# Graph message-passing layer: edge MLP, scatter-sum, node update, normalisation

A Trainium2 kernel in raw Bass, and a series of changes to it. Each change is traced through the code, then its result is given.

The kernel first computes per-node terms on the Tensor engine and stores them to DRAM, then walks the edges in groups of 1024, eight tiles of 128. For each group the Pool queue gathers x rows into one of 12 `edge_in` slots, the Vector engine writes one-hot columns and the Scalar engine writes edge attributes; the Tensor engine transposes the slot and runs the two edge layers in the alternating banks `z_ps[v % 2]`. The Vector engine reduces the messages to `pair`, the Tensor engine sums them into a 48-node window in `agg_ps`, and the Vector engine adds that window into `sums`. Lots of finished nodes are updated, normalised and stored between groups, and a separate path serves inputs that the flag marks as general. Counting semaphores order the queues against each other; `done(0, v)`, which is `v + 1`, names group `v` on most of them.

## The inputs

The reference program's inputs, by name, type and shape:

~~~text
x: float32 [12500, 64]
src: int32 [400000]
dst: int32 [400000]
edge_attr_16: float32 [400000, 16]
L0_gnn_W1: float32 [144, 64]
L0_gnn_b1: float32 [64]
L0_gnn_W2: float32 [64, 64]
L0_gnn_b2: float32 [64]
L0_gnn_W3: float32 [128, 64]
L0_gnn_b3: float32 [64]
~~~

## The kernel

This version passes the check below. Parts that the changes do not touch are left out, as marked.

~~~python
import concourse.bass as bass
import concourse.mybir as mybir
from contextlib import ExitStack
def gnn_layer(nc, x, src, dst, edge_attr, W1, b1, W2, b2, W3, b3, out):
    F32, I32, F32R = mybir.dt.float32, mybir.dt.int32, mybir.dt.float32r
    ALU, ACT, AX = mybir.AluOpType, mybir.ActivationFunctionType, mybir.AxisListType
    P = 128
    N, H = x.shape
    E, D = edge_attr.shape
    T = 8
    HT = T // 2
    G = P * T
    FULL = E // G
    TT = (E - FULL * G) // P
    assert 0 < TT < T and E == FULL * G + TT * P and 2 * H == P and T * D == P
    NG = FULL + 1
    WIN = P - H - D
    LASTW = N - WIN
    IOTA, KEYS = slice(WIN, 2 * WIN), slice(2 * WIN, 2 * WIN + P)
    UPD = slice(KEYS.stop, HT * P)
    OH, XS, EA = slice(0, WIN), slice(WIN, WIN + H), slice(WIN + H, P)
    NT = -(-N // P)
    NPAD = NT * P
    N0 = (NT - 1) * P
    NREM = N - N0
    EPS = 1e-5
    C = HT * P
    B = 24
    BODIES = FULL // B
    S = 12
    CH = 8
    RING = 3
    NW = 6
    LEAD = 4
    CHUNKS = FULL // CH
    EARLY, BANKS_A_SLOT = 4, 7
    assert B % S == 0 and B == CH * RING and B % NW == 0 and FULL - CHUNKS * CH < CH - 1 and FULL > BODIES * B
    LT = B * G * N // (E * P)
    LN = LT * P
    PER_GROUP = LN // B
    LOTS = BODIES - 1
    LAST_T = NT - LOTS * LT
    SETTLED = 4
    LOT_READ, LOT_SUM, LOT_SILU, LOT_MEAN, LOT_SQ, LOT_STD, LOT_NORM, LOT_STORE = 8, (9, 10), 12, 12, 13, 21, 22, 23
    LOT_LOAD = 2
    LH = LT // 2
    assert LN % B == 0 and LT % 2 == 0 and LAST_T == T and LT < T and SETTLED <= LOT_READ - 2
    QF = FULL // P
    QR = FULL - QF * P
    Q = QF + 1
    PER_BODY = 22
    PICKED = T - 1
    PARTS = 2
    ROW_SETS = 3
    HB = C // H
    ROUNDS = 2
    PICK_BANKS = 3
    PLACES = ROUNDS * HB
    SETS = -(-NT // PLACES)
    PIECES = [(r, c) for r in range(ROUNDS) for c in range(SETS) if c * PLACES + r * HB < NT]
    NP = len(PIECES)
    FIRST = 3
    ROW_MASK, PLACE_SHIFT = P - 1, (PLACES - 1).bit_length()
    PLACE_MASK = P * (PLACES - 1)
    SET_MASK = P * ((1 << (SETS - 1).bit_length()) - 1)
    assert 1 << PLACE_SHIFT == PLACES and (SET_MASK + P) * PLACES > NPAD and SETS * P <= 1024
    def spot(piece):
        return FIRST + piece * B // (PER_BODY * NP)
    def ended(n, r):
        return n * NP + max(j for j, (of, _) in enumerate(PIECES) if of == r)
    PICKS = 0
    while spot(ended(PICKS, ROUNDS - 1)) + LEAD + 1 < FULL:
        PICKS += 1
    BEGUN = [spot(n * NP) for n in range(PICKS)]
    TARGET = [spot(ended(n, ROUNDS - 1)) + LEAD + 1 for n in range(PICKS)]
    PICK_OF = {g: n for n, g in enumerate(TARGET)}
    assert len(set(BEGUN)) == len(PICK_OF) == PICKS and all(e - NP * (ROW_SETS - 1) < n * NP for n in range(PICKS)
                                                            for e in [ended(n, ROUNDS - 1)])
    KEYS_IN, ROWS_IN = ({b - back: n for n, b in enumerate(BEGUN)} for back in (2, 2))
    FIND_IN = {BEGUN[n] - 3: TARGET[n] // CH for n in range(PICKS) if n == 0 or TARGET[n - 1] // CH < TARGET[n] // CH}
    HALF_STEP = PER_BODY * NP // (2 * B)
    def read_in(n, r):
        e = ended(n, r)
        return spot(e) - (e < HALF_STEP or spot(e - HALF_STEP) < spot(e))
    READ_IN = {}
    for n in range(PICKS):
        for r in range(ROUNDS):
            READ_IN.setdefault(read_in(n, r), []).append((n, r))
    def ended_by(g, n, r):
        return spot(ended(n, r)) <= g
    def picked(g):
        return g in PICK_OF
    def tiles_of(g):
        return TT if g == FULL else T - picked(g)
    def rows_landed(k, v):
        def upto(g):
            return sum(tiles_of(h) for h in range(g % S, g + 1, S))
        return 16 * upto(k * B + v)
    ctx = ExitStack()
    with ctx:
        def sb(name, shape, dt=F32):
            return ctx.enter_context(nc.sbuf_tensor(name, shape, dt))
        def pb(name, banks=()):
            return ctx.enter_context(nc.psum_tensor(name, [P, *banks, C], F32))
        def sem(name):
            return ctx.enter_context(nc.semaphore(name))
        node_d = nc.dram_tensor("node_terms", [NPAD, 2 * H], F32, kind="Internal").ap()
# ... lines 108 to 117 left out
        X_AT, X_END = Q * G, Q * G + NT * H
        X_MID = (X_AT + X_END) // 2
        CHECKED = 5 + 3 * (Q + 1)
        CASTS = 12
# ... lines 122 to 127 left out
        w_node = sb("w_node", [P, 2, 2, H])
        b_node = sb("b_node", [P, 2, H])
        w2_bd = sb("w2_bd", [P, P])
        w3a = sb("w3a", [P, H])
        b1_col = sb("b1_col", [P, 1])
        b2_rep = sb("b2_rep", [P, H])
        base_bc = sb("base_bc", [P, Q * P])
        base_i = sb("base_i", [1, Q * P], I32)
        no_node = sb("no_node", [P, T], I32)
        hi = sb("hi", [P, Q])
        lo = sb("lo", [P, Q])
        base_g = sb("base_g", [P, Q])
        base_diag = sb("base_diag", [P, Q, P])
        early = sb("early", [P, Q])
# ... lines 142 to 192 left out
        s_nodec = sem("node_terms_copied")
        s_noded = [sem("node_terms_stored0"), sem("node_terms_stored1")]
        s_clear = sem("sums_cleared")
        s_src = [sem(f"src_loaded{q}") for q in range(RING)]
        s_dst = [sem(f"dst_loaded{q}") for q in range(RING)]
        s_ea = [sem(f"ea_loaded{q}") for q in range(RING)]
        s_tail = sem("tail_src_loaded")
        s_tail_dst = sem("tail_dst_loaded")
        s_tail_ea = sem("tail_ea_loaded")
        s_win = [sem(f"window_loaded{w}") for w in range(NW)]
        s_xg = [sem(f"x_gathered{s}") for s in range(S)]
        s_eac = sem("ea_placed")
        s_rel = sem("dst_rel_made")
        s_oh = sem("onehot_made")
        s_in_T = sem("edge_in_transposed")
        s_in_c = sem("edge_in_copied")
        s_z1 = sem("z1_done")
        s_h = sem("h_done")
        s_z2 = sem("z2_done")
        s_biased = sem("z2_biased")
        s_msg = sem("messages_done")
        s_cut = sem("tail_cut")
        s_every = sem("tiles_summed")
        s_masked = sem("messages_masked")
        s_other = sem("second_node_summed")
        s_pair = sem("pair_made")
# ... lines 219 to 245 left out
            def __init__(self, of):
                self.term, self.x = sem(f"{of}_term_loaded"), sem(f"{of}_x_loaded")
                self.read, self.summed, self.z3 = sem(f"{of}_read"), sem(f"{of}_summed"), sem(f"{of}_z3_done")
                self.upd, self.res, self.tot = sem(f"{of}_update_done"), sem(f"{of}_residual_added"), sem(f"{of}_features_summed")
                self.cen, self.sq, self.sqr = sem(f"{of}_centred"), sem(f"{of}_squared"), sem(f"{of}_squares_summed")
                self.var, self.std, self.rstd = sem(f"{of}_variance_done"), sem(f"{of}_std_done"), sem(f"{of}_rstd_done")
                self.norm, self.out = sem(f"{of}_normalised"), sem(f"{of}_stored")
# ... lines 253 to 255 left out
        ANY = 2
        SRC, DST = 0, 1
        REST = CHUNKS * CH
# ... lines 259 to 271 left out
        BANKS = [(k, min(k + HT, NT)) for k in range(0, NT, HT)]
        assert all((b - a) % 2 == 0 for a, b in BANKS)
        staged = [h_T[:, :], lot_T[:, 0:C]]
        node_v = node_d.rearrange("(k p) c -> p k c", p=P)
        def row(w):
            return w.rearrange("(a n) -> a n", a=1)
        def column(w):
            return w.rearrange("(n a) -> n a", a=1)
        msg_all = msg[:, :, :, :].rearrange("p c a f -> p (c a f)")
        def done(k, v):
            return k * B + (v + 1)
        def ring(v):
            return v // CH % RING, v % CH
        def loaded(k, v):
            return k * 16 + 16 * (v // B + 1)
        @block.sync
        def _(sp):
            def load_chunk(c, q):
                sp.dma_start(src_i[:, q, :, :], src_c[c]).then_inc(s_src[q], 16)
                sp.dma_start(dst_i[:, q, :, :], dst_c[c]).then_inc(s_dst[q], 16)
                sp.dma_start(ea[:, q, :, :], ea_c[c]).then_inc(s_ea[q], 16)
            def load_rest(q):
                many = FULL - REST
                sp.dma_start(src_i[:, q, 0:many, :], src_r).then_inc(s_src[q], 16)
                sp.dma_start(dst_i[:, q, 0:many, :], dst_r).then_inc(s_dst[q], 16)
                sp.dma_start(ea[:, q, 0:many, :], ea_r).then_inc(s_ea[q], 16)
                sp.dma_start(src_i[:, q, many, 0:TT], src_t).then_inc(s_tail, 16)
                sp.dma_start(dst_i[:, q, many, 0:TT], dst_t).then_inc(s_tail_dst, 16)
                sp.dma_start(dst_i[:, q, many, TT:T], no_node[:, TT:T]).then_inc(s_tail_dst, 16)
                sp.dma_start(ea[:, q, many, 0:TT * D], ea_t).then_inc(s_tail_ea, 16)
            sp.dma_start(src_i[:, 0, :, :], src_c[0]).then_inc(s_src[0], 16)
            sp.dma_start(dst_g[:, 0:QF, :],
                         dst[0:QF * P * G].rearrange("(q p e) -> p q e", p=P, e=G)).then_inc(s_dst_g, 16)
            sp.wait_ge(s_zeroed, 1)
            sp.dma_start(dst_g[0:QR, QF, :],
                         dst[QF * P * G:FULL * G].rearrange("(p e) -> p e", e=G)).then_inc(s_dst_g, 16)
            sp.dma_start(dst_g[QR:QR + 1, QF, 0:TT * P], row(dst[FULL * G:E])).then_inc(s_dst_g, 16)
            sp.dma_start(dst_g[QR:QR + 1, QF, TT * P:G],
                         row(dst[FULL * G:FULL * G + G - TT * P])).then_inc(s_dst_g, 16)
            sp.dma_start(tail_dst[:, :], dst_t).then_inc(s_dst_g, 16)
            sp.dma_start(xs[:, 0:NT - 1, :],
# ... lines 313 to 327 left out
            def load_window(g, w):
                at = sp.value_load(base_i[0:1, bass.ds(g, 1)], min_val=0, max_val=LASTW)
                sp.dma_start(w_in[OH, w, :], node_d[bass.ds(at, WIN), 0:H]).then_inc(s_win[w], 16)
            def load_lot(n, b):
                sp.wait_ge(lots.out, n * 16 + 16)
                sp.dma_start(y[:, 0:LT, :], x[bass.ds(b * LN, LN), :].rearrange("(k p) f -> p k f", p=P)).then_inc(lots.x, 16)
                sp.dma_start(term[:, 0:LT, :],
                             node_d[bass.ds(b * LN, LN), H:2 * H].rearrange("(k p) f -> p k f", p=P)).then_inc(lots.term, 16)
            def store_lot(n, b):
                sp.wait_ge(lots.norm, n + 1)
                sp.dma_start(out[bass.ds(b * LN, LN), :].rearrange("(k p) f -> p k f", p=P), y[:, 0:LT, :]).then_inc(lots.out, 16)
            def body(k, with_lot=True, last=False):
                for u in range(B):
                    sp.wait_ge(s_z1, done(k, u))
                    load_window(k * B + (u + NW), u % NW)
                    if with_lot and u == LOT_LOAD:
                        load_lot(k - 1, k - 1)
                    if u % CH == CH - 1:
                        if not last:
                            load_chunk(k * RING + (RING + u // CH), u // CH)
                        elif u < CH:
                            load_rest(u // CH)
                    if with_lot and u == LOT_STORE:
                        store_lot(k - 1, k - 1)
            def redo(first):
                with sp.Fori(0, LOTS) as b:
                    load_lot(b + first, b)
                    store_lot(b + first, b)
                sp.wait_ge(lots.out, 16 * (first + LOTS + 1))
            for n in range(2):
                sp.wait_ge(s_noded[n], 16 * len(BANKS[n::2]))
            with sp.If(general == 0):
                for g in range(NW):
# ... lines 361 to 378 left out
                def load_any(g):
                    sp.dma_start(src_i[:, 0, 0, :], src_v[g]).then_inc(a_load, 16)
                    sp.dma_start(dst_i[:, 0, 0, :], dst_v[g]).then_inc(a_load, 16)
                    sp.dma_start(ea[:, 0, 0, :], ea_v[g]).then_inc(a_load, 16)
# ... lines 383 to 402 left out
        def _(pool):
            nc.gpsimd.memset(ident[:], 0.0).then_inc(s_ident, 1)
            pool.wait_ge(s_ident, 1)
            nc.gpsimd.affine_select(out=ident[:], in_=ident[:], compare_op=ALU.not_equal, fill=1.0, base=0,
                                    pattern=[[-1, P]], channel_multiplier=1).then_inc(s_ident, 1)
            nc.gpsimd.iota(iota[:], pattern=[[1, P]], base=0, channel_multiplier=0,
                           allow_small_or_imprecise_dtypes=True).then_inc(s_const, 1)
            nc.gpsimd.iota(early[:], pattern=[[P * PER_GROUP, Q]], base=-PER_GROUP * SETTLED, channel_multiplier=PER_GROUP,
                           allow_small_or_imprecise_dtypes=True).then_inc(s_const, 1)
            nc.gpsimd.iota(key_of[:], pattern=[[P, SETS]], base=0, channel_multiplier=1,
                           allow_small_or_imprecise_dtypes=True).then_inc(s_const, 1)
            nc.gpsimd.iota(place_of[:], pattern=[[P, PLACES]], base=0, channel_multiplier=0,
                           allow_small_or_imprecise_dtypes=True).then_inc(s_const, 1)
            def gather(indices, to_slot, tiles, arrived):
                for t in range(tiles):
                    pool.indirect_dma_start(
                        out=edge_in[:, to_slot, t, XS], out_offset=None, in_=x[:, :],
                        in_offset=bass.IndirectOffsetOnAxis(ap=indices[:, t:t + 1], axis=0),
                    ).then_inc(arrived, 16)
            def fill(k, v, tiles):
                q, column_of = ring(v)
                if column_of == 0:
                    pool.wait_ge(s_src[q], loaded(k, v))
                    pool.nop(nofuse=True)
                gather(src_i[:, q, column_of, :], v % S, tiles, s_xg[v % S])
            for g in range(S):
                if g >= EARLY:
                    pool.wait_ge(s_node, min(len(BANKS), (g - EARLY) * BANKS_A_SLOT + 5))
                fill(0, g, tiles_of(g))
            pool.wait_ge(s_flag, 1)
            general = pool.value_load(flags_i[0:1, 0:1], min_val=0, max_val=1)
            with pool.If(general == 0):
                def refill(k, v, tiles):
                    pool.wait_ge(s_in_T, done(k, v - S))
                    pool.nop(nofuse=True)
                    fill(k, v, tiles)
                for g in range(S, FULL):
                    refill(0, g, tiles_of(g))
                pool.wait_ge(s_in_T, FULL - S + 1)
                pool.wait_ge(s_tail, 16)
                gather(src_i[:, ring(FULL)[0], FULL % CH, :], FULL % S, TT, s_xg[FULL % S])
            with pool.Else():
                def gather_both(tiles):
                    gather(src_i[:, 0, 0, :], SRC, tiles, a_gath[SRC])
                    gather(dst_i[:, 0, 0, :], DST, tiles, a_gath[DST])
                with pool.Fori(0, FULL) as g:
                    pool.wait_ge(a_load, g * 48 + 48)
                    pool.nop(nofuse=True)
                    gather_both(T)
                pool.wait_ge(a_load, FULL * 48 + 48)
                gather_both(TT)
        @block.scalar
        def _(act):
# ... lines 456 to 468 left out
            def cast(n):
                a, b = BANKS[n]
                nc.scalar.copy(parts[:, 0, a:b, :], xs[:, a:b, :]).then_inc(s_cast, 1)
# ... lines 472 to 474 left out
            for n, (a, b) in enumerate(BANKS):
                act.wait_ge(s_xT, n + 1)
                if n >= 2:
                    act.wait_ge(s_node, n - 1)
                nc.scalar.copy(in_T[:, n % 2, 0:(b - a) * H], in_ps[:, n % 2, 0:(b - a) * H]).then_inc(s_xTc, 1)
                if n + CASTS < len(BANKS):
                    cast(n + CASTS)
                elif n == len(BANKS) - CASTS:
                    act.wait_ge(s_chk, CHECKED)
                    nc.scalar.copy(sums[:, 0:X_AT], zero_col[:, :].to_broadcast([P, X_AT]))
                elif n == len(BANKS) - CASTS + 4:
                    nc.scalar.copy(sums[:, X_END:NPAD], zero_col[:, :].to_broadcast([P, NPAD - X_END])).then_inc(s_clear, 1)
            act.wait_ge(s_split, len(BANKS))
            nc.scalar.copy(sums[:, X_AT:X_MID], zero_col[:, :].to_broadcast([P, X_MID - X_AT])).then_inc(s_clear, 1)
            def place_ea(k, v, tail=False):
                q, column_of = ring(v)
                act.wait_ge(s_ea[q], loaded(k, v))
                if tail:
                    act.wait_ge(s_tail_ea, 16)
                nc.scalar.copy(edge_in[:, v % S, :, EA],
                               ea[:, q, column_of, :].rearrange("p (t d) -> p t d", d=D)).then_inc(s_eac, 1)
            def copy_inputs(k, v):
                act.wait_ge(s_in_T, done(k, v))
                nc.scalar.copy(in_T[:, :, :], in_ps[:, :, :]).then_inc(s_in_c, 1)
            def first_silu(k, v):
                act.wait_ge(s_z1, done(k, v))
                nc.scalar.activation(h_T[:, :], z_ps[v % 2][:, :], ACT.Silu, bias=b1_col[:, :]).then_inc(s_h, 1)
            def second_silu(k, v):
                act.wait_ge(s_biased, done(k, v))
                nc.scalar.activation(z_ps[v % 2][:, :], z_ps[v % 2][:, :], ACT.Silu, bias=zero_col[:, :]).then_inc(s_msg, 1)
            act.wait_ge(s_flag, 1)
            general = act.value_load(flags_i[0:1, 0:1], min_val=0, max_val=1)
            late = act.value_load(flags_i[1:2, 0:1], min_val=0, max_val=1)
            def read_lot(n, b):
                nc.scalar.copy(lot_T[:, :], sums[:, bass.ds(b * LN, LN)]).then_inc(lots.read, 1)
            def update(of, n, m):
                act.wait_ge(of.summed, n * 2 + 2)
                nc.scalar.activation(term[:, 0:m, :], term[:, 0:m, :], ACT.Silu, bias=zero_col[:, :]).then_inc(of.upd, 1)
            def deviation(of, n, m):
                act.wait_ge(of.var, n + 1)
                nc.scalar.activation(rstd[:, 0:m], var[:, 0:m], ACT.Sqrt).then_inc(of.std, 1)
                nc.scalar.activation(tables[:, :], zero_col[:, :], ACT.Silu, bias=zero_col[:, :])
            def step(g):
                k, u = g // B, g % B
                with_lot = 0 < k < BODIES
                second_silu(0, g)
                first_silu(0, g + 1)
                if g + 2 <= FULL:
                    copy_inputs(0, g + 2)
                if g + LEAD <= FULL:
                    place_ea(0, g + LEAD, tail=g + LEAD == FULL)
                if with_lot and u == LOT_READ:
                    act.wait_ge(s_added, done(0, g - 2))
                    read_lot(k - 1, k - 1)
                if with_lot and u == LOT_SILU:
                    update(lots, k - 1, LT)
                if with_lot and u == LOT_STD:
                    deviation(lots, k - 1, LT)
            def redo(first):
                with act.Fori(0, LOTS) as b:
                    act.wait_ge(s_sums, 1)
                    read_lot(b + first, b)
                    update(lots, b + first, LT)
                    deviation(lots, b + first, LT)
            with act.If(general == 0):
                for g in range(LEAD):
                    place_ea(0, g)
                copy_inputs(0, 0)
                first_silu(0, 0)
                copy_inputs(0, 1)
                for g in range(FULL):
                    step(g)
                second_silu(0, FULL)
                with act.If(late == 1):
                    redo(LOTS)
            with act.Else():
                def any_group(g, loaded_to, tiles):
                    act.wait_ge(a_load, loaded_to)
                    nc.scalar.copy(edge_in[:, SRC, 0:tiles, EA],
                                   ea[:, 0, 0, 0:tiles * D].rearrange("p (t d) -> p t d", d=D)).then_inc(a_eac, 1)
                    act.wait_ge(a_z1, g + 1)
                    nc.scalar.activation(h_T[:, :], z1_ps[:, :], ACT.Silu, bias=b1_col[:, :]).then_inc(a_h, 1)
                    act.wait_ge(a_biased, g + 1)
                    nc.scalar.activation(msg_all, msg_all, ACT.Silu, bias=zero_col[:, :]).then_inc(a_msg, 1)
                act.wait_ge(a_clear, 1)
                with act.Fori(0, FULL) as g:
                    any_group(g, g * 48 + 48, T)
# ... lines 562 to 566 left out
        def _(dve):
            steps = [0]
            def step_of(ins):
                ins.then_inc(s_chk, 1)
                steps[0] += 1
                dve.wait_ge(s_chk, steps[0])
# ... lines 573 to 604 left out
            def most_changes(dst_of, n, to, out_of):
                rows = dst_of.shape[1]
                changed = to[:, 0:rows * (n - 1)].rearrange("p (r t) -> p r t", t=n - 1)
                many = to[:, rows * (n - 1):rows * n]
                step_of(nc.vector.tensor_tensor(changed, dst_of[:, :, 1:n], dst_of[:, :, 0:n - 1], ALU.not_equal))
                step_of(nc.vector.tensor_reduce(many, changed, AX.X, ALU.add))
                step_of(nc.vector.tensor_reduce(out_of, many, AX.X, ALU.max))
# ... lines 612 to 626 left out
            for n, (a, b) in enumerate(BANKS):
# ... lines 628 to 633 left out
                nc.vector.tensor_add(staged[n % 2][:, 0:(b - a) * P].rearrange("p (k c) -> p k c", c=P),
                                     pick_ps[n % 2][:, 0:(b - a) * P].rearrange("p (k c) -> p k c", c=P),
                                     b_node[:, :, :].rearrange("p a f -> p (a f)").unsqueeze(1).to_broadcast([P, b - a, P])
                                     ).then_inc(s_nodec, 1)
            dve.wait_ge(s_split, len(BANKS))
            nc.vector.memset(sums[:, X_MID:X_END], 0.0).then_inc(s_clear, 1)
            def window_start(g):
                return dve.value_load(base_i[0:1, bass.ds(g, 1)], min_val=0, max_val=LASTW)
            def prepare(k, v, tail=False):
                q, column_of = ring(v)
                c = v // CH
                if column_of == 0:
                    n = FULL - REST + 1 if v == REST else CH
                    dve.wait_ge(s_dst[q], loaded(k, v))
                    if v == REST:
                        dve.wait_ge(s_tail_dst, 16 * 2)
                    nc.vector.tensor_tensor(dst_rel[:, c % 2, 0:n, :], dst_i[:, q, 0:n, :],
                                            base_bc[:, v:v + n].unsqueeze(2).to_broadcast([P, n, T]), ALU.subtract).then_inc(s_rel, 1)
                    dve.wait_ge(s_rel, c + 1)
                    nc.vector.tensor_tensor(beyond[:, c % 2, 0:n, :], dst_rel[:, c % 2, 0:n, :],
                                            dst_rel[:, c % 2, 0:n, 0:1].to_broadcast([P, n, T]), ALU.not_equal).then_inc(s_beyond, 1)
                nc.vector.tensor_tensor(
                    edge_in[:, v % S, :, OH], agg_ps[:, IOTA].unsqueeze(1).to_broadcast([P, T, WIN]),
                    dst_rel[:, c % 2, column_of, :].unsqueeze(2).to_broadcast([P, T, WIN]), ALU.is_equal).then_inc(s_oh, 1)
            def bias_z2():
                return nc.vector.tensor_add(msg[:, :, :, :].rearrange("p c a f -> p (c a) f"),
                                            z2_ps[:, :].rearrange("p (k f) -> p k f", f=H),
                                            b2_rep[:, :].unsqueeze(1).to_broadcast([P, T, H]))
            def add_bias(k, v):
                dve.wait_ge(s_z2, done(k, v))
                z2 = z_ps[v % 2][:, :].rearrange("p (k f) -> p k f", f=H)
                nc.vector.tensor_add(z2, z2, b2_rep[:, :].unsqueeze(1).to_broadcast([P, T, H])).then_inc(s_biased, 1)
            def pair_messages(k, v, tail=False):
                dve.wait_ge(s_msg, done(k, v))
                if tail:
                    for tile in range(TT, T):
                        at = tile % HT * P + tile // HT * H
                        ins = nc.vector.memset(z_ps[v % 2][:, at:at + H], 0.0)
                    ins.then_inc(s_cut, 1)
                    dve.wait_ge(s_cut, 1)
                nc.vector.tensor_reduce(every[:, :], z_ps[v % 2][:, :].rearrange("p (k f) -> p f k", f=H),
                                        AX.X, ALU.add).then_inc(s_every, 1)
                dve.wait_ge(s_every, done(k, v))
                dve.wait_ge(s_beyond, v // CH + 1)
                messages = z_ps[v % 2][:, :].rearrange("p (c a f) -> p c a f", a=2, f=H)
                nc.vector.tensor_mul(messages, messages,
                                     beyond[:, v // CH % 2, v % CH, :].rearrange("p (a c) -> p c a", a=2).unsqueeze(3).to_broadcast([P, HT, 2, H])
                                     ).then_inc(s_masked, 1)
                dve.wait_ge(s_masked, done(k, v))
                nc.vector.tensor_reduce(pair[:, v % 2, 1, :], z_ps[v % 2][:, :].rearrange("p (k f) -> p f k", f=H),
                                        AX.X, ALU.add).then_inc(s_other, 1)
                dve.wait_ge(s_other, done(k, v))
                nc.vector.tensor_sub(pair[:, v % 2, 0, :], every[:, :], pair[:, v % 2, 1, :]).then_inc(s_pair, 1)
            def add_messages(k, v):
                at = window_start(k * B + v)
                if v == 0:
                    dve.wait_ge(s_clear, 3)
                dve.wait_ge(s_agg, done(k, v))
                window = sums[:, bass.ds(at, WIN)]
                nc.vector.tensor_add(window, window, agg_ps[:, OH]).then_inc(s_added, 1)
            def find_rows(c):
                q = c % RING
                dve.wait_ge(s_src[q], 16 * (c // RING + 1))
                of = src_i[:, q, :, PICKED]
                nc.vector.tensor_scalar(find_i[:, 0, :], of, ROW_MASK, None, ALU.bitwise_and).then_inc(s_find, 1)
                nc.vector.tensor_scalar(find_i[:, 1, :], of, PLACE_SHIFT, SET_MASK, ALU.logical_shift_right,
                                        ALU.bitwise_and).then_inc(s_find, 1)
                nc.vector.tensor_scalar(find_i[:, 2, :], of, PLACE_MASK, None, ALU.bitwise_and).then_inc(s_find, 1)
                dve.wait_ge(s_find, (c - TARGET[0] // CH) * 3 + 3)
                nc.vector.tensor_tensor(find_key[:, c % 2, :], find_i[:, 0, :], find_i[:, 1, :], ALU.add).then_inc(s_found, 1)
                nc.vector.tensor_copy(find_place[:, :], find_i[:, 2, :]).then_inc(s_found, 1)
                dve.wait_ge(s_found, (c - TARGET[0] // CH) * 2 + 2)
                for r in range(ROUNDS):
                    nc.vector.tensor_tensor(hot_place[r][:, c % 2, :, :],
                                            place_of[:, r * HB:r * HB + HB].unsqueeze(1).to_broadcast([P, CH, HB]),
                                            find_place[:, :].unsqueeze(2).to_broadcast([P, CH, HB]), ALU.is_equal)
            def make_rows(n):
                dve.wait_ge(s_keys, n + 1)
                nc.vector.tensor_tensor(rows_T[:, n % ROW_SETS, :, :], agg_ps[:, KEYS].unsqueeze(1).to_broadcast([P, SETS, P]),
                                        key_of[:, :].unsqueeze(2).to_broadcast([P, SETS, P]), ALU.is_equal).then_inc(s_rowsT, 1)
            def pick(n, r):
                at = n * ROUNDS + r
                dve.wait_ge(s_round, at + 1)
                rows = pick_ps[at % PICK_BANKS][:, :].rearrange("p (k f) -> p k f", f=H)
                hot = hot_place[r][:, TARGET[n] // CH % 2, TARGET[n] % CH, :].unsqueeze(2).to_broadcast([P, HB, H])
                if r == 0:
                    if n:
                        dve.wait_ge(s_row, n)
                    nc.vector.tensor_mul(kept[:, :, :], rows, hot).then_inc(s_picked, 1)
                else:
                    dve.wait_ge(s_picked, at)
                    dve.nop(nofuse=True)
                    nc.vector.copy_predicated(kept[:, :, :], hot, rows).then_inc(s_picked, 1)
                    dve.wait_ge(s_picked, at + 1)
                    nc.vector.tensor_reduce(edge_in[:, TARGET[n] % S, PICKED, XS], kept[:, :, :].rearrange("p k f -> p f k"),
                                            AX.X, ALU.add).then_inc(s_row, 1)
# ... lines 730 to 732 left out
            def add_term(of, n, a, b, ps, z3, by):
                dve.wait_ge(of.z3, z3)
                dve.wait_ge(of.term, n * 16 + 16)
                nc.vector.tensor_add(term[:, a:b, :], term[:, a:b, :], ps.rearrange("p (k f) -> p k f", f=H)).then_inc(of.summed, by)
            def mean(of, n, m, x_loaded):
                dve.wait_ge(of.upd, n + 1)
                dve.wait_ge(of.x, x_loaded)
                nc.vector.tensor_add(y[:, 0:m, :], y[:, 0:m, :], term[:, 0:m, :]).then_inc(of.res, 1)
                dve.wait_ge(of.res, n + 1)
                nc.vector.tensor_reduce(total[:, 0:m], y[:, 0:m, :], AX.X, ALU.add).then_inc(of.tot, 1)
            def squares(of, n, m):
                dve.wait_ge(of.tot, n + 1)
                nc.vector.scalar_tensor_tensor(out=y[:, 0:m, :], in0=total[:, 0:m].unsqueeze(2).to_broadcast([P, m, H]),
                                               scalar=-1.0 / H, in1=y[:, 0:m, :], op0=ALU.mult, op1=ALU.add).then_inc(of.cen, 1)
                dve.wait_ge(of.cen, n + 1)
                nc.vector.tensor_mul(term[:, 0:m, :], y[:, 0:m, :], y[:, 0:m, :]).then_inc(of.sq, 1)
            def variance(of, n, m):
                dve.wait_ge(of.sq, n + 1)
                nc.vector.tensor_reduce(var[:, 0:m], term[:, 0:m, :], AX.X, ALU.add).then_inc(of.sqr, 1)
                dve.wait_ge(of.sqr, n + 1)
                nc.vector.tensor_scalar(var[:, 0:m], var[:, 0:m], 1.0 / H, EPS, ALU.mult, ALU.add).then_inc(of.var, 1)
            def normalise(of, n, m):
                dve.wait_ge(of.std, n + 1)
                nc.vector.reciprocal(rstd[:, 0:m], rstd[:, 0:m]).then_inc(of.rstd, 1)
                dve.wait_ge(of.rstd, n + 1)
                nc.vector.tensor_mul(y[:, 0:m, :], y[:, 0:m, :],
                                     rstd[:, 0:m].unsqueeze(2).to_broadcast([P, m, H])).then_inc(of.norm, 1)
            def step(g):
                k, u = g // B, g % B
                with_lot = 0 < k < BODIES
                for n, r in READ_IN.get(g, ()):
                    if ended_by(g, n, r):
                        pick(n, r)
                add_bias(0, g + 1)
                pair_messages(0, g + 1, tail=g + 1 == FULL)
                for n, r in READ_IN.get(g, ()):
                    if not ended_by(g, n, r):
                        pick(n, r)
                if g in FIND_IN:
                    find_rows(FIND_IN[g])
                dve.wait_ge(s_agg, done(0, g))
                if g + LEAD <= FULL:
                    prepare(0, g + LEAD, tail=g + LEAD == FULL)
                if g in ROWS_IN:
                    make_rows(ROWS_IN[g])
                if with_lot and u in LOT_SUM:
                    half = LOT_SUM.index(u)
                    add_term(lots, k - 1, half * LH, half * LH + LH, agg_ps[:, UPD.start:UPD.start + LH * H],
                             k * 2 - 1 + half, 1)
                if 0 < (g + 1) // B < BODIES and (g + 1) % B == LOT_READ:
                    dve.wait_ge(lots.read, (g + 1) // B)
                add_messages(0, g)
                if with_lot and u == LOT_MEAN:
                    mean(lots, k - 1, LT, k * 16)
                if with_lot and u == LOT_SQ:
                    squares(lots, k - 1, LT)
                if with_lot and u == LOT_SQ + 1:
                    variance(lots, k - 1, LT)
                if with_lot and u == LOT_NORM:
                    normalise(lots, k - 1, LT)
            def redo(first):
                with dve.Fori(0, LOTS) as b:
                    add_term(lots, b + first, 0, LT, pick_ps[0][:, 0:LT * H], b * 2 + (first * 2 + 2), 2)
                    mean(lots, b + first, LT, (b + first) * 16 + 16)
                    squares(lots, b + first, LT)
                    variance(lots, b + first, LT)
                    normalise(lots, b + first, LT)
            with dve.If(general == 0):
                for g in range(LEAD):
                    if g >= 2:
                        dve.wait_ge(s_oh, g - 1)
                    prepare(0, g)
                add_bias(0, 0)
                pair_messages(0, 0)
                for g in range(FULL):
                    step(g)
                add_messages(0, FULL)
                dve.wait_ge(s_added, NG)
                nc.vector.memset(done_mark[:, :], 0.0).then_inc(s_sums, 1)
                with dve.If(late == 1):
# ... lines 813 to 854 left out
        def _(pe):
# ... lines 856 to 863 left out
            for n in range(len(BANKS) + 1):
# ... lines 865 to 872 left out
                if n:
# ... lines 874 to 877 left out
                    for j in range((b - a) // 2):
                        last = nc.tensor.matmul(pick_ps[(n - 1) % 2][:, j * 2 * P:(j + 1) * 2 * P],
                                                in_T[:, (n - 1) % 2, j * P:(j + 1) * P],
                                                w_node[:, :, :, :].rearrange("p a b f -> p (a b f)"), start=True, stop=True)
                    last.then_inc(s_node, 1)
            pe.wait_ge(s_nodec, len(BANKS))
            pe.wait_ge(s_flag, 1)
            def transpose_tiles(s):
                for t in range(T):
                    last = nc.tensor.transpose(in_ps[:, t // HT, t % HT * P:(t % HT + 1) * P],
                                               edge_in[:, s, t, :], ident[:, :])
                return last
            def transpose_inputs(k, v):
                pe.wait_ge(s_oh, done(k, v))
                pe.wait_ge(s_eac, done(k, v))
                pe.wait_ge(s_xg[v % S], rows_landed(k, v))
                if picked(k * B + v):
                    pe.wait_ge(s_row, PICK_OF[k * B + v] + 1)
                transpose_tiles(v % S).then_inc(s_in_T, 1)
            def first_layer(k, v):
                pe.wait_ge(s_win[v % NW], k * (16 * (B // NW)) + 16 * (v // NW + 1))
                pe.wait_ge(s_in_c, done(k, v))
                if v >= 2:
                    wait_for_pair(k, v - 2)
                nc.tensor.matmul(z_ps[v % 2][0:H, :], w_in[:, v % NW, :], in_T[:, 0, :], start=True, stop=True)
                nc.tensor.matmul(z_ps[v % 2][H:P, :], w_in[:, v % NW, :], in_T[:, 1, :], start=True, stop=True).then_inc(s_z1, 1)
            def by_edges(to):
                for c in range(HT):
                    last = nc.tensor.matmul(to[:, c * P:(c + 1) * P], h_T[:, c * P:(c + 1) * P], w2_bd[:, :],
                                            start=True, stop=True)
                return last
            def second_layer(k, v):
                pe.wait_ge(s_h, done(k, v))
                by_edges(z_ps[v % 2]).then_inc(s_z2, 1)
            def spread_keys(n):
                c = TARGET[n] // CH
                pe.wait_ge(s_found, (c - TARGET[0] // CH) * 2 + 2)
                nc.tensor.matmul(agg_ps[:, KEYS], find_key[:, c % 2, TARGET[n] % CH:TARGET[n] % CH + 1].to_broadcast([P, P]),
                                 ident_r[:, :], start=True, stop=True).then_inc(s_keys, 1)
            def wait_for_pair(k, v):
                pe.wait_ge(s_pair, done(k, v))
            def sum_messages(k, v, tail=False):
                for i, tile in ((0, 0), (1, TT - 1 if tail else T - 1)):
                    last = nc.tensor.matmul(agg_ps[i * H:(i + 1) * H, OH], pair[:, v % 2, i, :], edge_in[:, v % S, tile, OH],
                                            start=True, stop=True)
                last.then_inc(s_agg, 1)
            def pick_piece(n, piece):
                r, c = PIECES[piece]
                at = n * ROUNDS + r
# ... lines 927 to 939 left out
            def pieces(g):
                for piece in range(PICKS * NP):
                    if spot(piece) == g:
                        pick_piece(piece // NP, piece % NP)
            general = pe.value_load(flags_i[0:1, 0:1], min_val=0, max_val=1)
            late = pe.value_load(flags_i[1:2, 0:1], min_val=0, max_val=1)
            def update(of, ps, lot, m, by):
                for t in range(m):
                    last = nc.tensor.matmul(ps[:, t * H:(t + 1) * H], lot[:, t * P:(t + 1) * P], w3a[:, :],
                                            start=True, stop=True)
                last.then_inc(of.z3, by)
            def sum_up(g):
                k, u = g // B, g % B
                wait_for_pair(0, g)
                if g:
                    pe.wait_ge(s_added, done(0, g - 1))
                if g in KEYS_IN:
                    spread_keys(KEYS_IN[g])
                if 0 < k < BODIES and u in LOT_SUM:
                    half = LOT_SUM.index(u)
                    pe.wait_ge(lots.read, k)
                    update(lots, agg_ps[:, UPD], lot_T[:, half * LH * P:(half + 1) * LH * P], LH, 1)
                sum_messages(0, g, tail=g == FULL)
            def step(g):
                first_layer(0, g + 1)
                if g + 2 <= FULL:
                    transpose_inputs(0, g + 2)
                if g:
                    sum_up(g - 1)
                pieces(g)
                second_layer(0, g + 1)
            def redo(first):
                with pe.Fori(0, LOTS) as b:
                    pe.wait_ge(lots.read, b + (first + 1))
                    update(lots, pick_ps[0], lot_T, LT, 2)
                pe.wait_ge(lots.summed, (first + LOTS) * 2)
            with pe.If(general == 0):
                transpose_inputs(0, 0)
# ... lines 978 to 1014 left out
_INS = ["x", "src", "dst", "edge_attr_16", "L0_gnn_W1", "L0_gnn_b1", "L0_gnn_W2", "L0_gnn_b2", "L0_gnn_W3", "L0_gnn_b3"]
def kernel(**inputs):
# ... lines 1017 to 1022 left out
    for name in _INS:
        a = _np.ascontiguousarray(inputs[name])
        arrays[f"in_{name}_dram"] = a
        args.append(nc.dram_tensor(f"in_{name}_dram", a.shape, _mybir.dt.from_np(a.dtype), kind="ExternalInput").ap())
    out = nc.dram_tensor("out_0_dram", inputs["x"].shape, _mybir.dt.float32, kind="ExternalOutput").ap()
# ... lines 1028 to 1031 left out
~~~

## The check

Each version is built for the chip and then run in the instruction-level simulator with its race detector on. The run must end, and the outputs must be finite and agree with the reference within bounds. A version can fail by a data race (a PSUM bank conflict among them), a semaphore race, a deadlock, NaN or inf, wrong values, a read of memory that it has not written, or a refusal by the build. The simulator fills memory that was never written with NaN and refuses most reads of bytes that still belong to an earlier tile.

## Change 1, to the kernel above

~~~diff
--- before.py
+++ after.py
@@ -33,7 +33,6 @@
     NW = 6
     LEAD = 4
     CHUNKS = FULL // CH
-    EARLY, BANKS_A_SLOT = 4, 7
     assert B % S == 0 and B == CH * RING and B % NW == 0 and FULL - CHUNKS * CH < CH - 1 and FULL > BODIES * B
     LT = B * G * N // (E * P)
     LN = LT * P
@@ -90,8 +89,16 @@
         return spot(ended(n, r)) <= g
     def picked(g):
         return g in PICK_OF
+    FETCH = range(S + 2, LEAD - 1, -1)
+    ROWS = -(-P // len(FETCH))
+    EARLY = 4
+    def fetched(g):
+        return g % S == 0 and 2 * S <= g < FULL
+    def fetched_tile(g):
+        return T - 1 - picked(g)
+    ROWS_OF = {g - S - 6: g for g in range(FULL) if fetched(g)}
     def tiles_of(g):
-        return TT if g == FULL else T - picked(g)
+        return TT if g == FULL else T - picked(g) - fetched(g)
     def rows_landed(k, v):
         def upto(g):
             return sum(tiles_of(h) for h in range(g % S, g + 1, S))
@@ -132,6 +139,7 @@
         b1_col = sb("b1_col", [P, 1])
         b2_rep = sb("b2_rep", [P, H])
         base_bc = sb("base_bc", [P, Q * P])
+        row_i = sb("row_i", [1, 2, P], I32)
         base_i = sb("base_i", [1, Q * P], I32)
         no_node = sb("no_node", [P, T], I32)
         hi = sb("hi", [P, Q])
@@ -196,6 +204,8 @@
         s_src = [sem(f"src_loaded{q}") for q in range(RING)]
         s_dst = [sem(f"dst_loaded{q}") for q in range(RING)]
         s_ea = [sem(f"ea_loaded{q}") for q in range(RING)]
+        s_row_i = [sem(f"row_indices_loaded{j}") for j in range(2)]
+        s_fetched = [[sem(f"rows_fetched{j}_{o}") for o in range(2)] for j in range(2)]
         s_tail = sem("tail_src_loaded")
         s_tail_dst = sem("tail_dst_loaded")
         s_tail_ea = sem("tail_ea_loaded")
@@ -282,6 +292,9 @@
             return k * B + (v + 1)
         def ring(v):
             return v // CH % RING, v % CH
+        def fetch_of(g):
+            n = g // S - 2
+            return n % 2, n // 2
         def loaded(k, v):
             return k * 16 + 16 * (v // B + 1)
         @block.sync
@@ -336,10 +349,16 @@
             def store_lot(n, b):
                 sp.wait_ge(lots.norm, n + 1)
                 sp.dma_start(out[bass.ds(b * LN, LN), :].rearrange("(k p) f -> p k f", p=P), y[:, 0:LT, :]).then_inc(lots.out, 16)
+            def load_row_indices(g):
+                j, _ = fetch_of(g)
+                sp.dma_start(row_i[0:1, j, :], src_v[g:g + 1, :, fetched_tile(g)],
+                             allow_slow_non_contiguous=True).then_inc(s_row_i[j], 16)
             def body(k, with_lot=True, last=False):
                 for u in range(B):
                     sp.wait_ge(s_z1, done(k, u))
                     load_window(k * B + (u + NW), u % NW)
+                    if k * B + u in ROWS_OF:
+                        load_row_indices(ROWS_OF[k * B + u])
                     if with_lot and u == LOT_LOAD:
                         load_lot(k - 1, k - 1)
                     if u % CH == CH - 1:
@@ -426,8 +445,6 @@
                     pool.nop(nofuse=True)
                 gather(src_i[:, q, column_of, :], v % S, tiles, s_xg[v % S])
             for g in range(S):
-                if g >= EARLY:
-                    pool.wait_ge(s_node, min(len(BANKS), (g - EARLY) * BANKS_A_SLOT + 5))
                 fill(0, g, tiles_of(g))
             pool.wait_ge(s_flag, 1)
             general = pool.value_load(flags_i[0:1, 0:1], min_val=0, max_val=1)
@@ -514,6 +531,23 @@
                 act.wait_ge(of.var, n + 1)
                 nc.scalar.activation(rstd[:, 0:m], var[:, 0:m], ACT.Sqrt).then_inc(of.std, 1)
                 nc.scalar.activation(tables[:, :], zero_col[:, :], ACT.Silu, bias=zero_col[:, :])
+            def fetch_rows(g, part, soon):
+                j, before = fetch_of(g)
+                rows = range(part * ROWS, min(part * ROWS + ROWS, P))
+                early = EARLY if part else 0
+                first, to = (0, early) if soon else (early, ROWS)
+                if soon == (part > 0):
+                    if part == 0:
+                        act.wait_ge(s_row_i[j], before * 16 + 16)
+                        act.nop(nofuse=True)
+                    act.load(row_regs[0:len(rows)], row_i[0:1, j, rows.start:rows.stop])
+                for reg, r in list(zip(row_regs, rows))[first:to]:
+                    of = act.snap(reg, min_val=0, max_val=N - 1)
+                    act.dma_start(edge_in[r:r + 1, g % S, fetched_tile(g), XS], x[bass.ds(of, 1), :]).then_inc(s_fetched[j][r % 2], 16)
+            def fetch_for(g, soon):
+                for part, ahead in enumerate(FETCH):
+                    if fetched(g + ahead):
+                        fetch_rows(g + ahead, part, soon)
             def step(g):
                 k, u = g // B, g % B
                 with_lot = 0 < k < BODIES
@@ -523,6 +557,7 @@
                     copy_inputs(0, g + 2)
                 if g + LEAD <= FULL:
                     place_ea(0, g + LEAD, tail=g + LEAD == FULL)
+                fetch_for(g, soon=False)
                 if with_lot and u == LOT_READ:
                     act.wait_ge(s_added, done(0, g - 2))
                     read_lot(k - 1, k - 1)
@@ -536,6 +571,7 @@
                     read_lot(b + first, b)
                     update(lots, b + first, LT)
                     deviation(lots, b + first, LT)
+            row_regs = [act.alloc_register(f"row{i}") for i in range(ROWS)]
             with act.If(general == 0):
                 for g in range(LEAD):
                     place_ea(0, g)
@@ -893,6 +929,10 @@
                 pe.wait_ge(s_xg[v % S], rows_landed(k, v))
                 if picked(k * B + v):
                     pe.wait_ge(s_row, PICK_OF[k * B + v] + 1)
+                if fetched(v):
+                    j, before = fetch_of(v)
+                    for odd in range(2):
+                        pe.wait_ge(s_fetched[j][odd], (before + 1) * (P // 2 * 16))
                 transpose_tiles(v % S).then_inc(s_in_T, 1)
             def first_layer(k, v):
                 pe.wait_ge(s_win[v % NW], k * (16 * (B // NW)) + 16 * (v // NW + 1))
@@ -961,11 +1001,11 @@
                     update(lots, agg_ps[:, UPD], lot_T[:, half * LH * P:(half + 1) * LH * P], LH, 1)
                 sum_messages(0, g, tail=g == FULL)
             def step(g):
+                if g:
+                    sum_up(g - 1)
                 first_layer(0, g + 1)
                 if g + 2 <= FULL:
                     transpose_inputs(0, g + 2)
-                if g:
-                    sum_up(g - 1)
                 pieces(g)
                 second_layer(0, g + 1)
             def redo(first):
~~~

The change has the scalar queue fetch one tile's x rows singly for some groups, through row_i and row_regs, drops the Pool queue's s_node waits, and moves sum_up ahead of first_layer. Two things are to be checked: whether fetch_for issues all P rows of a fetched tile, each with its own part's indices in row_regs, and whether those rows reach edge_in only after the slot's previous group is transposed.

`FETCH` runs from 14 down to 4, eleven parts, and `ROWS` is 12, so part 10 has 8 rows. `step` calls `fetch_for` once, with `soon=False`. Part 0 has `early` 0, loads `row_regs` and issues 12 rows. For later parts `soon == (part > 0)` is false, so nothing is loaded, and `[first:to]` is 4 to 12: eight rows from each of parts 1 to 9, four from part 10. That is 88 rows of 128. The last 76 use part 0's indices, a second fault that only finished outputs would show.

Group 24 is the first one fetched, into slot 0, which held group 12. Its first rows follow `copy_inputs(0, 12)` in step 10, whose `s_in_T` wait of 13 names group 12. That place holds.

Half of the 88 rows are even, so `s_fetched[0][0]` ends at 44 × 16 = 704, while `transpose_inputs(0, 24)` waits for 1024. In step 22 `copy_inputs(0, 24)` waits for `s_in_T` at 25, which that transpose raises. Group 48 adds more only from scalar step 34, so both queues stand.

Verdict: it deadlocks.

Result: the version deadlocked.

~~~text
DeadlockException: Deadlock detected!
simulate(): machine quiescent with 7 timeline(s) still parked — deadlock:
  Core 0: PE waits for ACT, ACT waits for PE.
  The program has branches, so an instruction said to be still to come may never run.
  Core 0: PE is stuck at I-55877 (EventSemaphore, just before kernel.py:923): rows_fetched0_0 (Sem130) is 704 and must be >= 1024. ACT I-17270 (DMACopy, kernel.py:546) would add 16, but comes 232 instructions after I-16541, where ACT is stuck; 659 more instructions would add to it.
  Core 0: ACT is stuck at I-16541 (TensorCopy, kernel.py:515): edge_in_transposed (Sem158) is 24 and must be >= 25. PE I-55885 (Matmult, kernel.py:923) would add 1, but comes 8 instructions after I-55877, where PE is stuck; 366 more instructions would add to it.
[cut]
~~~

## Change 2, to the kernel above

~~~diff
--- before.py
+++ after.py
@@ -33,7 +33,6 @@
     NW = 6
     LEAD = 4
     CHUNKS = FULL // CH
-    EARLY, BANKS_A_SLOT = 4, 7
     assert B % S == 0 and B == CH * RING and B % NW == 0 and FULL - CHUNKS * CH < CH - 1 and FULL > BODIES * B
     LT = B * G * N // (E * P)
     LN = LT * P
@@ -426,8 +425,6 @@
                     pool.nop(nofuse=True)
                 gather(src_i[:, q, column_of, :], v % S, tiles, s_xg[v % S])
             for g in range(S):
-                if g >= EARLY:
-                    pool.wait_ge(s_node, min(len(BANKS), (g - EARLY) * BANKS_A_SLOT + 5))
                 fill(0, g, tiles_of(g))
             pool.wait_ge(s_flag, 1)
             general = pool.value_load(flags_i[0:1, 0:1], min_val=0, max_val=1)
~~~

The change removes the s_node waits that paced the Pool queue's first S gathers against the node-term matmuls, together with the constants EARLY and BANKS_A_SLOT. Two things are to be checked: whether the edge_in slots that these gathers fill are free of any other use during the node-term phase, and whether the s_src wait in fill alone covers every src_i index that the gathers read.

`s_node` is raised behind matmuls that read `in_T` and `w_node` and write `pick_ps`; `act.wait_ge(s_node, n - 1)`, which guards the halves of `in_T`, stays. The gathers write `edge_in[:, to_slot, t, XS]`. Groups 0 to 11 take slots 0 to 11, one each, and the next gather into a slot comes from `refill`, still behind `s_in_T`. `prepare` and `place_ea` write the columns `OH` and `EA`, apart from `XS`. `transpose_inputs` stands after `pe.wait_ge(s_nodec, len(BANKS))` and waits for the slot's own `s_xg`. Groups 0 to 3 never had the removed wait, and no printed line of the node-term phase names `edge_in`. The slots are free.

`fill` waits at `column_of == 0`, groups 0 and 8, for `s_src[0]` and `s_src[1]` at 16. One chunk DMA fills all eight columns of a ring place, and the Trainium skill's DMA page says that the full 16 means all data has landed. Groups 0 to 7 read place 0, groups 8 to 11 place 1. `load_chunk` refills place 0 only after `s_z1` reaches 8, which needs those gathers landed. The indices are covered.

Verdict: it passes the check.

Result: the version passed the check.

## Change 3, on top of change 2

~~~diff
--- before.py
+++ after.py
@@ -130,6 +130,9 @@
         w3a = sb("w3a", [P, H])
         b1_col = sb("b1_col", [P, 1])
         b2_rep = sb("b2_rep", [P, H])
+        b2_hi = sb("b2_hi", [PARTS, H], F32R)
+        b2_parts = sb("b2_parts", [PARTS, H], F32R)
+        ones_r = sb("ones_r", [PARTS, P], F32R)
         base_bc = sb("base_bc", [P, Q * P])
         base_i = sb("base_i", [1, Q * P], I32)
         no_node = sb("no_node", [P, T], I32)
@@ -208,7 +211,7 @@
         s_z1 = sem("z1_done")
         s_h = sem("h_done")
         s_z2 = sem("z2_done")
-        s_biased = sem("z2_biased")
+        s_bias = sem("bias_parts_made")
         s_msg = sem("messages_done")
         s_cut = sem("tail_cut")
         s_every = sem("tiles_summed")
@@ -497,7 +500,7 @@
                 act.wait_ge(s_z1, done(k, v))
                 nc.scalar.activation(h_T[:, :], z_ps[v % 2][:, :], ACT.Silu, bias=b1_col[:, :]).then_inc(s_h, 1)
             def second_silu(k, v):
-                act.wait_ge(s_biased, done(k, v))
+                act.wait_ge(s_z2, done(k, v))
                 nc.scalar.activation(z_ps[v % 2][:, :], z_ps[v % 2][:, :], ACT.Silu, bias=zero_col[:, :]).then_inc(s_msg, 1)
             act.wait_ge(s_flag, 1)
             general = act.value_load(flags_i[0:1, 0:1], min_val=0, max_val=1)
@@ -656,10 +659,14 @@
                 return nc.vector.tensor_add(msg[:, :, :, :].rearrange("p c a f -> p (c a) f"),
                                             z2_ps[:, :].rearrange("p (k f) -> p k f", f=H),
                                             b2_rep[:, :].unsqueeze(1).to_broadcast([P, T, H]))
-            def add_bias(k, v):
-                dve.wait_ge(s_z2, done(k, v))
-                z2 = z_ps[v % 2][:, :].rearrange("p (k f) -> p k f", f=H)
-                nc.vector.tensor_add(z2, z2, b2_rep[:, :].unsqueeze(1).to_broadcast([P, T, H])).then_inc(s_biased, 1)
+            def split_bias():
+                dve.wait_ge(s_w, 16 * n_weights)
+                nc.vector.tensor_copy(ones_r[:, :], ones[0:PARTS, :])
+                nc.vector.tensor_copy(b2_hi[:, :], b2_rep[0:PARTS, :]).then_inc(s_bias, 1)
+                dve.wait_ge(s_bias, 1)
+                nc.vector.tensor_sub(b2_parts[:, :], b2_rep[0:PARTS, :], b2_hi[:, :]).then_inc(s_bias, 1)
+                dve.wait_ge(s_bias, 2)
+                nc.vector.tensor_copy(b2_parts[0:1, :], b2_hi[0:1, :]).then_inc(s_bias, 1)
             def pair_messages(k, v, tail=False):
                 dve.wait_ge(s_msg, done(k, v))
                 if tail:
@@ -668,6 +675,8 @@
                         ins = nc.vector.memset(z_ps[v % 2][:, at:at + H], 0.0)
                     ins.then_inc(s_cut, 1)
                     dve.wait_ge(s_cut, 1)
+                if v:
+                    dve.wait_ge(s_pair, done(k, v - 1))
                 nc.vector.tensor_reduce(every[:, :], z_ps[v % 2][:, :].rearrange("p (k f) -> p f k", f=H),
                                         AX.X, ALU.add).then_inc(s_every, 1)
                 dve.wait_ge(s_every, done(k, v))
@@ -760,7 +769,6 @@
                 for n, r in READ_IN.get(g, ()):
                     if ended_by(g, n, r):
                         pick(n, r)
-                add_bias(0, g + 1)
                 pair_messages(0, g + 1, tail=g + 1 == FULL)
                 for n, r in READ_IN.get(g, ()):
                     if not ended_by(g, n, r):
@@ -799,7 +807,7 @@
                     if g >= 2:
                         dve.wait_ge(s_oh, g - 1)
                     prepare(0, g)
-                add_bias(0, 0)
+                split_bias()
                 pair_messages(0, 0)
                 for g in range(FULL):
                     step(g)
@@ -898,14 +906,18 @@
                     wait_for_pair(k, v - 2)
                 nc.tensor.matmul(z_ps[v % 2][0:H, :], w_in[:, v % NW, :], in_T[:, 0, :], start=True, stop=True)
                 nc.tensor.matmul(z_ps[v % 2][H:P, :], w_in[:, v % NW, :], in_T[:, 1, :], start=True, stop=True).then_inc(s_z1, 1)
-            def by_edges(to):
+            def by_edges(to, start=True):
                 for c in range(HT):
                     last = nc.tensor.matmul(to[:, c * P:(c + 1) * P], h_T[:, c * P:(c + 1) * P], w2_bd[:, :],
-                                            start=True, stop=True)
+                                            start=start, stop=start or c == HT - 1)
                 return last
             def second_layer(k, v):
                 pe.wait_ge(s_h, done(k, v))
-                by_edges(z_ps[v % 2]).then_inc(s_z2, 1)
+                if v == 0:
+                    pe.wait_ge(s_bias, 3)
+                nc.tensor.matmul(z_ps[v % 2][:, :], ones_r[:, :], b2_parts[:, :].unsqueeze(1).to_broadcast([PARTS, T, H]),
+                                 start=True, stop=False)
+                by_edges(z_ps[v % 2], start=False).then_inc(s_z2, 1)
             def spread_keys(n):
                 c = TARGET[n] // CH
                 pe.wait_ge(s_found, (c - TARGET[0] // CH) * 2 + 2)
@@ -958,11 +970,11 @@
                     update(lots, agg_ps[:, UPD], lot_T[:, half * LH * P:(half + 1) * LH * P], LH, 1)
                 sum_messages(0, g, tail=g == FULL)
             def step(g):
+                if g:
+                    sum_up(g - 1)
                 first_layer(0, g + 1)
                 if g + 2 <= FULL:
                     transpose_inputs(0, g + 2)
-                if g:
-                    sum_up(g - 1)
                 pieces(g)
                 second_layer(0, g + 1)
             def redo(first):
~~~

The change adds b2 on the Tensor engine, through a ones_r by b2_parts matmul onto which by_edges accumulates, in place of add_bias, and moves sum_up ahead of first_layer. Two things are to be checked: whether the bias matmul and by_edges leave the full biased sum in every column of z_ps[v % 2], and whether s_bias at 3 covers the writes of both ones_r and b2_parts.

`ones_r` is 2 × 128 and the broadcast `b2_parts` 2 × 512, so the bias matmul, with `start=True`, writes all 128 partitions and 512 columns of its bank. By the Trainium skill's PSUM page, later matmuls without that flag add where it wrote. `by_edges` issues four of 128 columns, each column once. Row 0 is `b2_hi`, row 1 `b2_rep` minus `b2_hi`, so the ones restore b2. `s_h` frees the bank, and `s_z2` rises on the last matmul. The full sum stands.

`s_bias` rises with the `b2_hi` copy, the subtraction and the row 0 copy; 3 means `b2_parts` is done. The `ones_r` copy is ahead of all three on the same queue; three operations follow it, the last two behind completion waits. Both are covered.

With `add_bias` gone, `dve.wait_ge(s_pair, done(k, v - 1))` holds the next write of `every` behind the subtraction that reads it. For `g` above 1, `sum_up(g - 1)` needs `s_pair` at `g` and `s_added` at `g - 1`, both from Vector step `g - 2`, whose `s_agg` comes from Tensor step `g - 1`.

Verdict: it passes the check.

Result: the version passed the check.
